# A change to a kernel

A Trainium2 kernel in Tile. Each change is traced through the code before it is run; then its result is given, and at the end why.

## The inputs

From the reference program:

~~~python
kernel_name = 'mk_gnn_preln_d4_gnn_r8_0e4945'
~~~

The reference program's inputs, by name, type and shape:

~~~text
x: float32 [12500, 128]
src: int32 [200000]
dst: int32 [200000]
edge_attr_3: float32 [200000, 3]
edge_attr_64: float32 [200000, 64]
edge_weight1: float32 [200000, 1]
L0_gnn_W: float32 [128, 128]
L0_gnn_att_src: float32 [128]
L0_gnn_att_dst: float32 [128]
L0_gnn_bias: float32 [128]
L0_gnn_We: float32 [64, 128]
L0_gnn_be: float32 [128]
L1_gnn_Wq: float32 [128, 128]
L1_gnn_bq: float32 [128]
L1_gnn_Wk: float32 [128, 128]
L1_gnn_bk: float32 [128]
L1_gnn_Wv: float32 [128, 128]
L1_gnn_bv: float32 [128]
L1_gnn_We1: float32 [128, 1]
L1_gnn_be1: float32 [128]
L1_gnn_We2: float32 [8, 128]
L1_gnn_be2: float32 [8]
L1_gnn_Wo: float32 [128, 128]
L1_gnn_bo: float32 [128]
L1_gnn_ln_g: float32 [128]
L1_gnn_ln_b: float32 [128]
L2_gnn_W: float32 [128, 128]
L2_gnn_b: float32 [128]
L3_gnn_W_self: float32 [128, 128]
L3_gnn_W_neigh: float32 [128, 128]
L3_gnn_b: float32 [128]
L3_gnn_gamma: float32 [128]
L3_gnn_beta: float32 [128]
~~~

## The kernel

This version passes the check below. Parts that the changes do not touch are left out, as marked.

~~~python
import math
from contextlib import ExitStack
import numpy as np
import concourse.bacc as bacc
import concourse.bass as bass
import concourse.tile as tile
from concourse import mybir
from concourse._compat import with_exitstack
from concourse.bass_utils import run_bass_kernel_spmd
F32 = mybir.dt.float32
I32 = mybir.dt.int32
BF16 = mybir.dt.bfloat16
F16 = mybir.dt.float16
AF = mybir.ActivationFunctionType
OP = mybir.AluOpType
AX = mybir.AxisListType
PE = mybir.EngineType.PE
DVE = mybir.EngineType.DVE
ACT = mybir.EngineType.Activation
SP = mybir.EngineType.SP
PSUM = bass.MemoryType.PSUM
DRAM = bass.MemoryType.DRAM
P = 128
D = 128
N = 12500
NB = (N + P - 1) // P
NP = NB * P
NFULL = N // P
NREST = N - NFULL * P
E = 200000
R = 1600
RC = -(-R // P)
H = 8
HD = D // H
ED = D + H + 1
PARTS = 2
PART = STORED = F16
SCALE = 4096.0
G = 4
W = 2 * G
NT = -(-((E + NB * (P - 1)) // P) // W) * W
NG = NT // G
IC = -(-NT // P)
NW = -(-E // (G * P))
TB = 16
NS = NB * TB
OV = 56
NV = (NS + OV) // W
SV = NS // W
ROW = D + 5
FEW = 16
SPLIT = 36 * P
CLASSES = 2 * FEW
COLS = (SPLIT // FEW, (NP - SPLIT) // FEW)
LATE = 155
BELOW = 2
BUCKETS = NB * CLASSES
BC = -(-BUCKETS // P)
AT_ONCE = 4
ZB = 7
KEY_BITS = 0x30000000
NOWHERE = NP
GROUPS = [(b, min(b + 4, NB)) for b in range(0, NB, 4)]
# ... lines 64 to 70 stand in the diff
    return [(b, min(b + 4, hi)) for b in range(lo, hi, 4)]
def chunk_sign(c, level):
    if level < 17:
        return 1 if c == RC - 1 or (c >> (level - 15)) & 1 else -1
    if level == 17:
        return 1 if c == RC - 1 or 4 <= c < 8 else -1
    return 1 if c >= 8 else -1
IN_RANGE = "the chip computes it as a count over the first 97 blocks"
class Net:
    def __init__(self, tc, a, out):
        self.tc, self.nc, self.a, self.out = tc, tc.nc, a, out
        self.banks = 1
    def rows(self, v, n, parts=P):
        return bass.AP(tensor=v.tensor, offset=v.offset, ap=[[0, parts], [1, n]])
    def column(self, v, n):
        return bass.AP(tensor=v.tensor, offset=v.offset, ap=[[1, n], [1, 1]])
    def transposed(self, psum, out, in_, n):
        m = in_.shape[1]
        p = self.bank(psum)[:, :P]
        self.nc.tensor.transpose(p[:m, :n], in_, self.ident[:n, :n])
        self.nc.vector.tensor_copy(out, p[:m, :n])
    def bank(self, psum):
        return psum.tile([P, 512 * self.banks], F32, name="bank", bufs=2)
    def constants(self, pool, temp, psum):
        nc, a = self.nc, self.a
        ij = pool.tile([P, P], I32, name="ij")
        nc.gpsimd.iota(ij, pattern=[[1, P]], base=0, channel_multiplier=-1)
        self.ident = pool.tile([P, P], F32, name="ident")
        nc.vector.tensor_scalar(self.ident, ij, 0.0, None, op0=OP.is_equal)
        self.iota = pool.tile([P, P], F32, name="iota")
        nc.gpsimd.iota(self.iota, pattern=[[1, P]], base=0, channel_multiplier=0,
                       allow_small_or_imprecise_dtypes=True)
        self.lane = pool.tile([P, 1], F32, name="lane")
        nc.gpsimd.iota(self.lane, pattern=[[0, 1]], base=0, channel_multiplier=1,
                       allow_small_or_imprecise_dtypes=True)
        self.ones = pool.tile([P, P], F32, name="ones")
        nc.vector.memset(self.ones, 1.0)
        self.iotab = pool.tile([P, P], BF16, name="iotab")
        nc.vector.tensor_copy(self.iotab, self.iota)
        self.eps = pool.tile([P, 1], F32, name="eps")
        nc.vector.memset(self.eps, 1e-5)
        self.w0 = pool.tile([P, D + 2], F32, name="w0")
        nc.sync.dma_start(self.w0[:, :D], a["L0_gnn_W"])
        att = temp.tile([P, 2], F32, name="att")
        nc.sync.dma_start(att[:, 0:1], self.column(a["L0_gnn_att_src"], D))
        nc.sync.dma_start(att[:, 1:2], self.column(a["L0_gnn_att_dst"], D))
        w0t = temp.tile([P, P], F32, name="w0t")
        self.transposed(psum, w0t, self.w0[:, :D], D)
        p = self.bank(psum)
        nc.tensor.matmul(p[:, :2], w0t, att, start=True, stop=True)
        nc.vector.tensor_copy(self.w0[:, D:], p[:, :2])
        self.bias0 = pool.tile([P, D], F32, name="bias0")
        nc.sync.dma_start(self.bias0, self.rows(a["L0_gnn_bias"], D))
    def later_constants(self, pool, temp, psum):
        nc, a = self.nc, self.a
        def row(name, key, n=D):
            t = pool.tile([P, n], F32, name=name)
            nc.sync.dma_start(t, self.rows(a[key], n))
            return t
        def col(name, key):
            t = pool.tile([P, 1], F32, name=name)
            nc.sync.dma_start(t, self.column(a[key], D))
            return t
        def weight(name, key, out=None, flip=True):
            shape = a[key].shape
            raw = temp.tile([P, D], F32, name="raw", bufs=2)
            nc.sync.dma_start(raw[:shape[0], :shape[1]], a[key])
# ... lines 138 to 260 left out
    def sort_constants(self, pool):
# ... lines 262 to 280 left out
        for c in range(RC):
            sign = float(np.prod([chunk_sign(c, level) for level in range(15, 19)]))
# ... lines 283 to 298 left out
    def store_rows(self, flat, t):
        nc = self.nc
        whole = (RC - 1) * P
        nc.sync.dma_start(bass.AP(tensor=flat.tensor, offset=flat.offset, ap=[[P, P], [P * P, RC - 1], [1, P]]),
                          t[:, :RC - 1, :])
        nc.sync.dma_start(bass.AP(tensor=flat.tensor, offset=flat.offset + whole * P,
                                  ap=[[P, R - whole], [1, P]]), t[:R - whole, RC - 1, :])
    def load_rows(self, t, flat):
        nc = self.nc
        whole = (RC - 1) * P
        nc.sync.dma_start(t[:, :RC - 1, :],
                          bass.AP(tensor=flat.tensor, offset=flat.offset, ap=[[P, P], [P * P, RC - 1], [1, P]]))
        nc.sync.dma_start(t[:R - whole, RC - 1, :],
                          bass.AP(tensor=flat.tensor, offset=flat.offset + whole * P, ap=[[P, R - whole], [1, P]]))
# ... lines 313 to 323 left out
    def pack_buckets(self, key, own, other, more):
# ... lines 325 to 330 left out
        nc.vector.tensor_scalar(more, own, float(COLS[0]), float(FEW), op0=OP.is_ge, op1=OP.mult)
# ... lines 332 to 339 left out
    def unpack_buckets(self, own, other, more, key):
# ... lines 341 to 347 left out
        nc.vector.scalar_tensor_tensor(other, other, float(FEW), more, op0=OP.mult, op1=OP.add)
        nc.vector.tensor_scalar(more, more, float(FEW), float(SPLIT - FEW), op0=OP.is_ge, op1=OP.mult)
        nc.vector.tensor_tensor(other, other, more, op=OP.add)
    def sort(self, work, psum, keys, aux=None):
        nc = self.nc
        at, ax = 0, 0
        def flat(t):
            return t.rearrange("p c e -> p (c e)")
        def exchange(pieces, rest=(), both=True):
            nonlocal at
            k, o = flat(keys[at]), flat(keys[1 - at])
            if aux:
                mask, first = self.bank(psum), self.bank(psum)
                swap = work.tile([P, RC * P // 2], F32, name="swap")
                v = flat(aux[ax])
# ... lines 363 to 395 left out
        def turn(dst, src, level):
            for c0 in range(0, RC, 4):
# ... lines 398 to 400 left out
                for j in range(n):
                    c = c0 + j
                    cols = flat(src)[:, c * P:c * P + rows]
# ... lines 404 to 414 left out
                else:
                    nc.scalar.activation(flat(dst)[:, c0 * P:c0 * P + rows], p[:, 0, :rows], AF.Copy)
# ... lines 417 to 463 left out
    def items(self, pool, keep, psum, name, own, first):
# ... lines 465 to 483 left out
        nc.vector.tensor_scalar(low, self.lane, float(P), None, op0=OP.mult)
# ... lines 485 to 487 left out
        nc.vector.scalar_tensor_tensor(row[:NB, :], row[:NB, :], float(P), inside[:NB, :], op0=OP.mult, op1=OP.add)
# ... lines 489 to 493 left out
        nc.vector.memset(start[:, NB:], float(E))
# ... lines 495 to 523 left out
        tiles = keep.tile([1, NT], I32, name=f"tiles{name}")
        pw = psum.tile([P, IC, 2], F32, name="pw")
        for c0 in range(0, NT, 512):
            m = min(512, NT - c0)
# ... lines 528 to 530 left out
            nc.vector.tensor_scalar(ti[:nb, :], ti[:nb, :], cols[:nb, 0:1], None, op0=OP.is_ge)
# ... lines 532 to 537 left out
        nc.vector.tensor_scalar(blk, pw[:, :, 0], float(P), None, op0=OP.mult)
# ... lines 539 to 541 left out
        nc.vector.tensor_scalar(at, at, add[:, 0:1], float(R - 1), op0=OP.add, op1=OP.min)
# ... lines 543 to 545 left out
    def fill(self, pool, psum, name, pairs, own, other, idx, place, extra=None, lanes=None):
        nc = self.nc
        _, blk, rows = pairs
        for c in range(IC):
            m = min(P, NT - c * P)
# ... lines 551 to 577 left out
    def one_hot(self, pool, place, bufs=3):
# ... lines 579 to 582 left out
    def turned(self, psum, pool, hot, bufs=2):
# ... lines 584 to 590 left out
    def add_to_blocks(self, psum, acc, hot, values, blocks, n, bufs=4):
# ... lines 592 to 618 left out
    def count_of(self, pool, on, n):
        t = pool.tile([1, 1], I32, name="count")
        self.nc.vector.tensor_scalar(t, on[0:1, :], float(n), None, op0=OP.mult)
# ... lines 622 to 646 left out
    def bucket_starts(self, work, take, keys, firsts, shifted, lanes, places, over):
# ... lines 648 to 687 left out
        nc.vector.scalar_tensor_tensor(row, row, float(P), inside, op0=OP.mult, op1=OP.add)
# ... lines 689 to 739 left out
    def buckets(self, work, psum, table, lanes, place, finish, classes=CLASSES, zb=ZB):
# ... lines 741 to 800 left out
    def sum_again(self, work, psum, acc, table, bins, over):
        nc = self.nc
        idx, place, tiles = bins
        count = self.count_of(work, over, NT)
# ... lines 805 to 824 left out
    def windows(self, pool, psum, dram, lists, own, other, rel, ownf, otherf, size, count, lanes):
# ... lines 826 to 839 left out
        nc.vector.tensor_scalar(base, p[:, :RC], float(NP - P - 1), None, op0=OP.min)
        based = dram.tile([1, RC * P], F32, name=f"based{size}")
        nc.sync.dma_start(bass.AP(tensor=based.tensor, offset=based.offset, ap=[[1, P], [P, RC], [1, 1]]),
                          base[:, :, None])
        line = pool.tile([1, count], F32, name="line")
        nc.sync.dma_start(line, bass.AP(tensor=based.tensor, offset=based.offset, ap=[[count * size, 1], [size, count]]))
# ... lines 846 to 848 left out
        for i, e in enumerate((P - 1, (E - 1) % P)):
            nc.vector.tensor_sub(far[:, i, :], ownf[:, :, e], base)
            nc.vector.tensor_scalar(valid[:, i, :], ownf[:, :, e], float(NOWHERE), None, op0=OP.is_lt)
        nc.vector.tensor_scalar(far, far, float(P), None, op0=OP.is_ge)
        nc.vector.tensor_mul(far, far, valid)
        some = pool.tile([P, 2 + len(PREP)], F32, name="somefar")
        nc.vector.tensor_reduce(some[:, 0:1], far.rearrange("p a c -> p (a c)"), axis=AX.X, op=OP.add)
        last = (NW - LATE) * G - 1
        nc.vector.scalar_tensor_tensor(some[:, 1:2], ownf[:, last // P, P - 1:], float(SPLIT),
                                       self.ident[:, last % P:last % P + 1], op0=OP.is_ge, op1=OP.mult)
        for i, (_, hi) in enumerate(PREP):
            row = min(2 * after_step(hi), NW) * G
            if hi == NB or row >= NW * G:
                nc.vector.memset(some[:, 2 + i:3 + i], 0.0)
            else:
                nc.vector.scalar_tensor_tensor(some[:, 2 + i:3 + i], ownf[:, row // P, 0:1], float(hi * P),
                                               self.ident[:, row % P:row % P + 1], op0=OP.is_lt, op1=OP.mult)
        p = self.bank(psum)
        nc.tensor.matmul(p[:, :2 + len(PREP)], self.ones, some, start=True, stop=True)
        nc.vector.tensor_scalar(self.found[size], p[:, 0:2], 0.5, None, op0=OP.is_gt)
        nc.vector.tensor_reduce(self.soon, p[:, 2:2 + len(PREP)], axis=AX.X, op=OP.max)
# ... lines 870 to 875 left out
        nc.vector.tensor_scalar(none, ownf[:, RC - 1, :], float(NOWHERE), -1000.0, op0=OP.is_ge, op1=OP.mult)
# ... lines 877 to 906 left out
    def source_tiles(self, pool, psum, bufs, short, oblocks, obases, keys, shifted, values, firsts, lanes, lengths):
        nc = self.nc
        flat = [t.rearrange("p c e -> p (c e)") for t in bufs]
        idx, place, length = flat[0].bitcast(I32), flat[3], flat[1]
# ... lines 911 to 913 left out
        f, below = flat[0][:, :R], flat[1].bitcast(BF16)[:, :R]
# ... lines 915 to 928 left out
        nc.vector.tensor_scalar(on, self.lane, float(NB), None, op0=OP.is_lt)
# ... lines 930 to 938 left out
        nc.vector.tensor_scalar(plus, part[:, 2:3], float(P), None, op0=OP.mult)
        nc.vector.tensor_scalar(later, self.lane, float(2 * TB), None, op0=OP.is_ge)
        nc.vector.tensor_scalar(more, self.lane, -2.0 * TB, float(P), op0=OP.add, op1=OP.mult)
# ... lines 942 to 958 left out
        nc.vector.scalar_tensor_tensor(start, count, float(P), inside, op0=OP.mult, op1=OP.add)
# ... lines 960 to 962 left out
        nc.vector.tensor_scalar(over, over, -float(TB * P - P + 1), 0.0, op0=OP.add, op1=OP.max)
# ... lines 964 to 975 left out
        nc.vector.tensor_scalar(take, self.iota, ends[:, 0:1], None, op0=OP.is_ge)
        nc.vector.tensor_scalar(past, self.iota, ends[:, 1:2], None, op0=OP.is_ge)
# ... lines 978 to 984 left out
        nc.vector.tensor_scalar(past[:, 0:1], ends[:, 0:1], -float(P), float(3 * TB * P), op0=OP.mult, op1=OP.add)
# ... lines 986 to 996 left out
        nc.vector.tensor_scalar(blk, p[:, RC:], -1.0, float(P), op0=OP.add, op1=OP.mult)
# ... lines 998 to 1018 left out
        for t, flat in ((short, lanes), (far, lengths)):
            nc.sync.dma_start(flat.rearrange("(c p) e -> p c e", p=P), t)
# ... lines 1021 to 1032 left out
    def source_pairs(self, pool, key, sown, sother):
        nc = self.nc
        first = pool.tile([P, RC], F32, name="firstp")
        with self.tc.tile_pool(name="unpack", bufs=1) as work:
# ... lines 1037 to 1042 left out
            nc.vector.memset(first, float(NOWHERE))
# ... lines 1044 to 1047 left out
    def pair_lists(self, pool, psum, name, own, other, first, *more):
        idx = pool.tile([P, NT], I32, name=f"idx{name}")
        place = pool.tile([P, NT], F32, name=f"place{name}")
# ... lines 1051 to 1055 left out
    def layer0_table(self, dram, pool, work, psum, acc, x):
# ... lines 1057 to 1066 left out
        for c0, c1 in CHUNKS:
            k = c1 - c0
            self.layernorm_stats(work, ln, c0, c1, x[:, c0:c1, :])
            for lo, hi in groups(c0, c1):
# ... lines 1071 to 1076 left out
            at = slice(c0, c1)
# ... lines 1078 to 1083 left out
            for b in range(c0, c1, 7):
# ... lines 1085 to 1091 left out
            nc.scalar.dma_start(tb_view[:, at, :], tb[:, at, :])
            nc.vector.tensor_max(own, own, acc[:, at, D + 3])
            nc.vector.tensor_mul(acc[:, at, :D + 1], acc[:, at, :D + 1], own[:, :, None].to_broadcast([P, k, D + 1]))
            nc.vector.memset(acc[:, at, D + 1:ROW], 0.0)
            yield None
        ends = work.tile([P, 4], F32, name="ends")
        both = asd.rearrange("p b c -> p c b")
        nc.vector.tensor_reduce(ends[:, 0:2], both, axis=AX.X, op=OP.max)
        nc.vector.tensor_reduce(ends[:, 2:4], both, axis=AX.X, op=OP.min)
        nc.vector.tensor_scalar(ends[:, 2:4], ends[:, 2:4], -1.0, None, op0=OP.mult)
        most = self.spread_max(work, psum, ends)
        least = pool.tile([P, 1], F32, name="least")
        nc.vector.tensor_scalar(least, most[:, 2:3], -1.0, None, op0=OP.mult)
        far = work.tile([P, 2], F32, name="far")
        nc.vector.tensor_max(far, most[:, 0:2], most[:, 2:4])
        wide = pool.tile([P, 1], F32, name="wide")
        nc.vector.tensor_add(wide, far[:, 0:1], far[:, 1:2])
        nc.vector.tensor_scalar(wide, wide, 60.0, None, op0=OP.is_gt)
        yield asd, least, wide
    def layer0_edges(self, work, psum, acc, lists, background, prep):
        nc = self.nc
        idx, place, mask, blocks, bases = lists
        n = D + 2
        self.banks = 2
        steps = background(psum)
        pts = psum.tile([P, 4, W, 3], F32, name="pt", bufs=1)
        for s in range(-(-NW // 2)):
            lo, two = s * W, min(2, NW - 2 * s)
            m = two * G
            rows = work.tile([P, W, ROW], F32, name="rows", bufs=5)
            for j in range(m):
                self.gather(rows[:, j, :], self.hw, idx, lo + j)
            lane = work.tile([P, W * P], BF16, name="lanes", bufs=3)
            nc.sync.dma_start(lane[:, :m * P], self.rows(self.dlanes[lo:lo + m, :], m * P))
            near = work.tile([P, 2, 3], BF16, name="near", bufs=4)
            for i, v in enumerate(self.blocks_of(bases, 2 * s, two, [SP], NP - P - 1)):
                nc.sync.dma_start(near[:, i, :], self.tb[bass.ds(v, P), :])
            b = self.blocks_of(blocks, 2 * s, two, [DVE], NB - 2)
            mine = work.tile([P, W, P], BF16, name="mine", bufs=2)
            nc.vector.tensor_scalar(mine.rearrange("p g e -> p (g e)")[:, :m * P], lane[:, :m * P], self.lane, None,
                                    op0=OP.is_equal)
            pt = pts[:, s % 4]
            for j in range(m):
                nc.tensor.matmul(pt[:, j, :], mine[:, j, :], near[:, j // G, :], start=True, stop=True)
            w = work.tile([P, W], F32, name="weight", bufs=3)
            nc.vector.tensor_reduce(w[:, :m], pt[:, :m, :], axis=AX.X, op=OP.add)
            nc.vector.tensor_mul(w[:, :m], w[:, :m], rows[:, :m, D + 2])
            nc.vector.tensor_max(w[:, :m], w[:, :m], rows[:, :m, D + 3])
            minus = work.tile([P, W], F32, name="minus", bufs=3)
            nc.vector.tensor_scalar(minus[:, :m], w[:, :m], -1.0, None, op0=OP.mult)
            nc.vector.reciprocal(rows[:, :m, D + 1], w[:, :m])
            hot = work.tile([P, W, P], F32, name="weights", bufs=2)
            for j in range(m):
                at = place[:, lo + j:lo + j + 1]
                if j % G < 3:
                    off = work.tile([P, P], BF16, name="off", bufs=8)
                    nc.scalar.activation(off, self.iotab, AF.Abs, bias=at, scale=-1.0)
                    nc.scalar.activation(hot[:, j, :], off, AF.Relu, bias=w[:, j:j + 1], scale=minus[:, j:j + 1])
                else:
                    nc.vector.tensor_scalar(hot[:, j, :], self.iota, at, w[:, j:j + 1], op0=OP.is_equal, op1=OP.mult)
            p = psum.tile([P, 2, n], F32, name="psum", bufs=2)
            for i in range(two):
                for j in range(i * G, i * G + G):
                    nc.tensor.matmul(p[:, i, :], hot[:, j, :], rows[:, j, :n], start=j % G == 0, stop=j % G == G - 1)
                d = acc[:, bass.ds(b[i], 2), :n]
                for h in range(2):
                    nc.vector.scalar_tensor_tensor(d[:, h, :], p[:, i, :], mask[:, 2 * s + i, h:h + 1], d[:, h, :],
                                                   op0=OP.mult, op1=OP.add)
            next(steps, None)
            if s % 3 == 1:
                next(steps, None)
            prep(s)
        for _ in steps:
            pass
        self.banks = 1
    def layer0_wide(self, pool, acc, asd, least, wide, edges):
        nc, tc = self.nc, self.tc
        m, n = ROW, D + 1
        nc.vector.tensor_max(wide, wide, self.sparse)
        once = self.count_of(pool, wide, 1)
        with tc.tile_pool(name="l01", bufs=1) as work, tc.tile_pool(name="ps01", bufs=1, space=PSUM) as psum, \
                tc.For_i(0, once, 1):
            dbins = self.pair_lists(work, psum, "d", *edges)
            tiles = dbins[2]
            top = work.tile([P, NB], F32, name="top")
            nc.vector.tensor_scalar(top, asd[:, :, 0], least, None, op0=OP.subtract)
            with tc.For_i(0, NT, G) as lo:
                i, q = self.tiles_at(work, dbins, lo)
                rows = work.tile([P, G, m], F32, name="rows")
                for j in range(G):
                    self.gather(rows[:, j, :], self.hw, i, j)
                over = work.tile([P, G], F32, name="over")
                nc.vector.tensor_scalar(over, rows[:, :, D + 4], least, None, op0=OP.subtract)
                spread = work.tile([P, G, P], F32, name="spread")
                p = psum.tile([P, G, P], F32, name="pspread")
                for j in range(G):
                    nc.vector.tensor_scalar(spread[:, j, :], self.iota, q[:, j:j + 1],
                                            over[:, j:j + 1], op0=OP.is_equal, op1=OP.mult)
                    nc.tensor.transpose(p[:, j, :], spread[:, j, :], self.ident)
                peak = work.tile([P, G], F32, name="peak")
                nc.vector.tensor_reduce(peak, p, axis=AX.X, op=OP.max)
                blocks = self.blocks_of(tiles, lo, G, [DVE])
                for j in range(G):
                    d = top[:, bass.ds(blocks[j], 1)]
                    nc.vector.tensor_max(d, d, peak[:, j:j + 1])
            at = work.tile([P, NB, 2], F32, name="at")
            nc.vector.tensor_copy(at[:, :, 0], asd[:, :, 1])
            nc.vector.tensor_scalar(top, top, least, None, op0=OP.add)
            nc.vector.tensor_add(top, top, asd[:, :, 1])
            nc.vector.scalar_tensor_tensor(at[:, :, 1], top, 0.2, top, op0=OP.mult, op1=OP.max)
            own = work.tile([P, NB], F32, name="ownv")
            nc.vector.tensor_add(own, asd[:, :, 0], asd[:, :, 1])
            nc.vector.scalar_tensor_tensor(own, own, 0.2, own, op0=OP.mult, op1=OP.max)
            nc.vector.tensor_sub(own, own, at[:, :, 1])
            nc.scalar.activation(own, own, AF.Exp)
            nc.sync.dma_start(acc[:, :, :m], self.hw.rearrange("(b p) d -> p b d", p=P))
            nc.vector.tensor_mul(acc[:, :, :n], acc[:, :, :n], own[:, :, None].to_broadcast([P, NB, n]))
            nc.vector.memset(acc[:, :, n:m], 0.0)
            v = work.tile([P, G, n + 1], F32, name="weighted")
            nc.vector.memset(v[:, :, n:], 1.0)
            with tc.For_i(0, NT, G) as lo:
                i, q = self.tiles_at(work, dbins, lo)
                rows = work.tile([P, G, m], F32, name="rows")
                for j in range(G):
                    self.gather(rows[:, j, :], self.hw, i, j)
                blocks = self.blocks_of(tiles, lo, G, [DVE, PE])
                hot = self.one_hot(work, q, bufs=1)
                mine = self.turned(psum, work, hot, bufs=1)
                p = psum.tile([P, G, 2], F32, name="pat")
                for j in range(G):
                    nc.tensor.matmul(p[:, j, :], mine[:, j, :],
                                     at[:, bass.ds(blocks[j], 1), :].rearrange("p a c -> p (a c)"),
                                     start=True, stop=True)
                z = work.tile([P, G], F32, name="z")
                nc.vector.tensor_add(z, p[:, :, 0], rows[:, :, D + 4])
                nc.vector.scalar_tensor_tensor(z, z, 0.2, z, op0=OP.mult, op1=OP.max)
                nc.vector.tensor_sub(z, z, p[:, :, 1])
                nc.vector.tensor_scalar_min(z, z, 61.0)
                w = work.tile([P, G], F32, name="w")
                nc.scalar.activation(w, z, AF.Exp)
                for j in range(G):
                    nc.scalar.activation(v[:, j, :n], rows[:, j, :n], AF.Copy, scale=w[:, j:j + 1])
                self.add_to_blocks(psum, acc, hot, v, blocks, n + 1, bufs=1)
    def layer1_tables(self, work, psum, acc, ln, views):
        nc = self.nc
# ... lines 1237 to 1243 stand in the diff
            rden = work.tile([P, STEP], F32, name="rden", bufs=2)
            nc.vector.reciprocal(rden, acc[:, c0:c1, D])
            for b in range(k):
# ... lines 1247 to 1256 stand in the diff
                for j in range(n):
                    h = work.tile([P, D], F32, name="h", bufs=2)
                    nc.scalar.activation(h, x[:, lo + j, :], AF.Relu, bias=ln[1][:, c0 + lo + j:c0 + lo + j + 1],
                                         scale=ln[0][:, c0 + lo + j:c0 + lo + j + 1])
# ... lines 1261 to 1267 stand in the diff
                    p = bank()[:, :3 * D]
                    nc.tensor.matmul(p, self.onesb, self.parts, start=True, stop=False)
                    nc.tensor.matmul(p, ht[:, j, :], self.qkv, start=False, stop=True)
                    nc.scalar.activation(q[:, j, 0, :], p[:, :D], AF.Copy)
# ... lines 1272 to 1278 stand in the diff
    def cutoff(self, cut, turns, length):
        nc = self.nc
        nc.vector.tensor_scalar(turns, length, 0.1, None, op0=OP.mult)
        nc.vector.tensor_copy(cut, turns)
        nc.vector.scalar_tensor_tensor(cut, cut, -10.0, length, op0=OP.mult, op1=OP.add)
        nc.scalar.activation(cut, cut, AF.Sin, scale=math.pi / 10.0)
        nc.vector.tensor_mul(cut, cut, cut)
        nc.vector.tensor_scalar(cut, cut, -1.0, 1.0, op0=OP.mult, op1=OP.add)
        nc.vector.scalar_tensor_tensor(cut, length, 5.0, cut, op0=OP.is_lt, op1=OP.mult)
    def attention(self, work, psum, kvt, qd, acc, weighted, lists, length, cut, every):
        nc = self.nc
        idx, place, void, oblocks, obases = lists
        lengths, lanes = self.by_tile
        state = [{} for _ in range(NV)]
        wide = [P, W, H]
        pbs = psum.tile([P, 2, W, 2, H], F32, name="pb")
        def at(g):
            return slice(g * W, g * W + W)
        def spread(t, g):
            return bass.AP(tensor=t.tensor, offset=t.offset + g * W * P, ap=[[0, P], [1, W * P]])
        def load(g):
            s = state[g]
            s["near"] = work.tile([P, W * P], F32, name="near", bufs=3)
            nc.sync.dma_start(s["near"], spread(lengths, g))
            s["lanes"] = work.tile([P, W * P], F16, name="lanes", bufs=4)
            nc.sync.dma_start(s["lanes"], spread(lanes, g))
        def query(g):
            s = state[g]
            if g >= SV:
                q = work.tile([P, W, 2 * D], F16, name="queries", bufs=2)
                for j, base in enumerate(self.blocks_of(obases, (g - SV) * W, W, [SP], NP - P)):
                    nc.sync.dma_start(q[:, j, :], qd[bass.ds(base, P), :])
                s["query"] = [q[:, j, :] for j in range(W)]
            elif g % 2 == 0:
                q = work.tile([P, 2 * D], F16, name="query", bufs=3)
                b = g * W // TB
                nc.sync.dma_start(q, qd[b * P:b * P + P, :])
                s["query"] = [q] * W
            else:
                s["query"] = state[g - 1]["query"]
        def take(g):
            s = state[g]
            s["rows"] = [work.tile([P, G, 2 * D], F32, name="rows", bufs=10) for _ in range(W // G)]
            for j in range(W):
                self.gather(s["rows"][j // G][:, j % G, :], kvt, idx, g * W + j)
        def near(g):
            t = state[g]["near"]
            nc.scalar.activation(t, t, AF.Tanh, bias=self.be1, scale=self.we1)
        def mine(g):
            s = state[g]
            s["mine"] = []
            for i in range(W // G):
                t = work.tile([P, G, P], F16, name="mine", bufs=4)
                nc.vector.tensor_scalar(t.rearrange("p g e -> p (g e)"), s["lanes"][:, i * G * P:(i + 1) * G * P],
                                        self.lane, None, op0=OP.is_equal)
                s["mine"].append(t)
        def hot(g, i):
            s = state[g]
            t = work.tile([P, G, P], F32, name=f"hot{i}", bufs=2)
            p = place[:, g * W + i * G:g * W + (i + 1) * G]
            if i == 0:
                off = work.tile([P, G, P], BF16, name="off", bufs=2)
                for j in range(G):
                    nc.scalar.activation(off[:, j, :], self.iotab, AF.Abs, bias=p[:, j:j + 1], scale=-1.0)
                nc.scalar.activation(t, off, AF.Relu, bias=self.ones[:, 0:1], scale=-1.0)
            else:
                nc.vector.tensor_tensor(t, self.iotap[:, None, :].to_broadcast([P, G, P]),
# ... lines 1346 to 1363 left out
        def logits(g):
# ... lines 1365 to 1376 left out
            nc.vector.tensor_mul(lg, lg, cut[:, c, None].to_broadcast(wide))
# ... lines 1378 to 1426 left out
    def attend(self, work, psum, kvt, q, acc, v, idx, place, length, cut, void, near, lanes, tiles, lo, top=None,
# ... lines 1428 to 1462 left out
        nc.vector.tensor_mul(lg, lg, cut[:, :, None].to_broadcast([P, G, H]))
# ... lines 1464 to 1482 left out
    def layer1_edges(self, pool, kvt, qd, acc, lists, length, cut, slength, pairs, background):
# ... lines 1484 to 1488 left out
        nc.vector.memset(every, -1e30)
        with tc.tile_pool(name="l1a", bufs=1) as work, tc.tile_pool(name="ps11", bufs=1, space=PSUM) as psum:
# ... lines 1491 to 1493 left out
            with tc.manual_schedule():
                steps = background(work, lambda: both[:, 1, :])
                for i, _ in enumerate(self.attention(work, psum, kvt, qd, acc, weighted, lists, length, cut, every)):
# ... lines 1497 to 1509 left out
        nc.vector.tensor_scalar(near, near, -60.0, None, op0=OP.is_ge)
# ... lines 1511 to 1515 left out
        count = self.count_of(pool, far, NT)
        shift = pool.tile([P, H], F32, name="shift")
        with tc.For_i(0, once, 1), ExitStack() as stack:
            nc.vector.memset(acc, 0.0)
            nc.vector.memset(every, -1e30)
            tlengths, tlanes = self.by_tile
            with tc.tile_pool(name="l1p", bufs=1) as lists1, tc.tile_pool(name="ps14", bufs=1, space=PSUM) as psum:
                tlength = lists1.tile([P, NT], F32, name="tlength")
                idx, place, tiles = self.pair_lists(lists1, psum, "s", *self.source_pairs(lists1, *pairs), (slength, tlength, tlengths), tlanes)
                tcut = lists1.tile([P, NT], F32, name="tcut")
                tvoid = lists1.tile([P, NT], F32, name="tvoid")
                nc.vector.tensor_scalar(tcut, place, -1.0, float(P - 1), op0=OP.mult, op1=OP.add)
                nc.vector.tensor_max(tcut, tcut, place)
                nc.vector.tensor_scalar(tvoid, tcut, float(P - 1), -1e30, op0=OP.is_gt, op1=OP.mult)
                self.cutoff(tcut, lists1.tile([P, NT], I32, name="turns"), tlength)
# ... lines 1531 to 1535 left out
            def again(work, psum, lo, **more):
# ... lines 1537 to 1539 left out
                p, n, c, u = (work.tile([P, G], F32, name=f"{name}a") for name in ("place", "length", "cut", "void"))
# ... lines 1541 to 1548 left out
            with tc.tile_pool(name="ps13", bufs=1, space=PSUM) as psum:
                with tc.For_i(0, NT, G) as lo:
# ... lines 1551 to 1554 left out
            with tc.tile_pool(name="ps13", bufs=1, space=PSUM) as psum:
                with tc.For_i(0, NT, G) as lo:
# ... lines 1557 to 1563 left out
    def layer1_out(self, x, ln, acc, eps):
        nc, tc = self.nc, self.tc
        with tc.tile_pool(name="l1c", bufs=2) as work, tc.tile_pool(name="ps13", bufs=2, space=PSUM) as psum:
            nc.vector.tensor_copy(self.outdeg, acc[:, :, D + H])
            rden = work.tile([P, NB, H], F32, name="rden", bufs=1)
            ln2 = self.layernorm(work, "inner")
            for c0, c1 in CHUNKS:
                nc.vector.tensor_add(rden[:, c0:c1, :], acc[:, c0:c1, D:D + H],
                                     eps[:, None, :].to_broadcast([P, c1 - c0, H]))
                nc.vector.reciprocal(rden[:, c0:c1, :], rden[:, c0:c1, :])
                inner = work.tile([P, CHUNK, D], F32, name="inner")
                for lo, hi in groups(c0, c1):
# ... lines 1576 to 1579 left out
                    nc.vector.tensor_mul(o[:, :k].rearrange("p g (h d) -> p g h d", h=H),
                                         acc[:, lo:hi, :D].rearrange("p g (h d) -> p g h d", h=H),
                                         rden[:, lo:hi, :, None].to_broadcast([P, k, H, HD]))
# ... lines 1583 to 1594 left out
                self.layernorm_stats(work, ln2, c0, c1, inner)
                for lo, hi in groups(c0, c1):
# ... lines 1597 to 1602 left out
                yield c0, c1
# ... lines 1604 to 1608 left out
        taken, groups_in, per = 0, NV * W // G, TB // G
# ... lines 1610 to 1643 left out
    def layer2_table(self, dram, pool, x, acc, chunks):
# ... lines 1645 to 1647 left out
        with tc.tile_pool(name="l20", bufs=1) as work:
            ln, scaled = self.layernorm(work), self.layernorm(work, "scaled")
            for c0, c1 in chunks:
# ... lines 1651 to 1655 left out
                self.layernorm_stats(work, ln, c0, c1, x[:, c0:c1, :])
                self.scale(scaled, ln, c0, c1, dinv)
                for lo, hi in groups(c0, c1):
# ... lines 1659 to 1685 left out
    def layer2_out(self, x, acc, y, dinv):
        nc, tc = self.nc, self.tc
        y_view = y.rearrange("(b p) d -> p b d", p=P)
        with tc.tile_pool(name="l2o", bufs=2) as work, tc.tile_pool(name="ps23", bufs=2, space=PSUM) as psum:
            by = work.tile([P, NB], F32, name="by", bufs=1)
            nc.vector.tensor_scalar(by, dinv, 1.0 / SCALE, None, op0=OP.mult)
            for c0, c1 in CHUNKS:
                more = work.tile([P, CHUNK, D], F32, name="more", bufs=3)
                nc.sync.dma_start(more[:, :c1 - c0], y_view[:, c0:c1, :])
                for lo, hi in groups(c0, c1):
# ... lines 1696 to 1709 left out
                yield c0, c1
    def layer3_table(self, dram, keep, x, chunks):
# ... lines 1712 to 1720 left out
        with tc.tile_pool(name="l3t", bufs=1) as pool, tc.tile_pool(name="ps3t", bufs=1, space=PSUM) as psum:
# ... lines 1722 to 1730 left out
            for c0, c1 in chunks:
                self.layernorm_stats(pool, ln, c0, c1, x[:, c0:c1, :])
                self.scale(table_ln, ln, c0, c1)
                for lo, hi in groups(c0, c1):
# ... lines 1735 to 1739 left out
    def late_sums(self, keep, work, psum, table, lists):
# ... lines 1741 to 1747 left out
        nc.vector.tensor_scalar(slot, slot, float(low), float(low), op0=OP.max, op1=OP.subtract)
# ... lines 1749 to 1811 left out
                    p = psum.tile([P, 512], F32, name="py").rearrange("p (b e) -> p b e", e=P)
# ... lines 1813 to 1817 left out
                    p = psum.tile([P, 512], F32, name="py")[:, :k * P].rearrange("p (b e) -> p b e", e=P)
# ... lines 1819 to 1825 left out
                p = psum.tile([P, 512], F32, name="py")[:, :COLS[0]]
# ... lines 1827 to 1851 left out
            mult = pool.tile([P, 1], F32, name="mult")
# ... lines 1853 to 1894 left out
def gnn(ctx: ExitStack, tc: tile.TileContext, a, out):
    nc = tc.nc
    net = Net(tc, a, out)
    dram = ctx.enter_context(tc.tile_pool(name="dram", bufs=1, space=DRAM))
    keep = ctx.enter_context(tc.tile_pool(name="keep", bufs=1))
    net.spare = dram.tile([1, G * P], F32, name="spare")
    net.spare16 = dram.tile([1, G * P], F16, name="spare16")
    net.indeg = keep.tile([P, NB], F32, name="indeg")
    net.outdeg = keep.tile([P, NB], F32, name="outdeg")
# ... lines 1904 to 1908 left out
    bufs = [late.tile([P, RC, P], F32, name=f"list{i}") for i in range(5)]
    flat = [t.rearrange("p c e -> p (c e)") for t in bufs]
# ... lines 1911 to 1917 left out
    net.load_x = load_x
    def rows(name, dtype):
        return dram.tile([R, P], dtype, name=name)
    net.found = {n: keep.tile([P, 2], F32, name=f"found{n}") for n in (G, W)}
    net.sparse = net.found[G][:, 0:1]
    net.early = keep.tile([P, 1], F32, name="early")
    net.soon = keep.tile([P, 1], F32, name="soon")
    with tc.tile_pool(name="x00", bufs=1, side="right") as xpool, tc.tile_pool(name="bin", bufs=1) as pool, \
# ... lines 1926 to 1941 left out
        nc.tensor.matmul(count, net.ones, some, start=True, stop=True)
        nc.vector.tensor_scalar(some, count, 0.5, None, op0=OP.is_gt)
        unsorted = net.count_of(pool, some, 1)
        with tc.tile_pool(name="dsort", bufs=1) as more, tc.For_i(0, unsorted, 1):
            keys = [more.tile([P, RC, P], F32, name=f"keyd{i}") for i in range(2)]
            net.pack(keys[0], own, other)
            *_, (key, _) = net.sort(more, psum, keys)
            net.unpack(own, other, key)
        net.store_rows(down, own)
        net.store_rows(dother, other)
        dfirst = keep.tile([P, RC], F32, name="dfirst")
        nc.vector.memset(dfirst, float(NOWHERE))
        nc.vector.tensor_copy(dfirst[:, :RC - 1], own[:, :RC - 1, 0])
        nc.vector.tensor_copy(dfirst[:R - (RC - 1) * P, RC - 1:], own[:R - (RC - 1) * P, RC - 1, 0:1])
        edges = down, dother, dfirst
        lists = (dlist.tile([P, R], I32, name="idxd"), dlist.tile([P, R], F32, name="placed"),
                 dlist.tile([P, NW, 2], F32, name="mask"), dlist.tile([1, NW], I32, name="firstb"),
                 dlist.tile([1, NW], I32, name="based"))
        net.dlanes = rows("dlanes", BF16)
        with tc.tile_pool(name="l00", bufs=1) as work, tc.tile_pool(name="ps00", bufs=1, space=PSUM) as psum2:
            table = net.layer0_table(dram, dlist, work, psum2, acc, x)
            scores = None
            for _ in net.windows(work, psum, dram, lists, own, other, falls, bufs[3], bufs[4], G, NW,
                                 net.dlanes):
                scores = next(table, None) or scores
            for more in table:
                scores = more or scores
            asd, least, wide = scores
            nc.vector.tensor_max(net.early, net.found[G][:, 0:1], net.found[G][:, 1:2])
    late_lists = [dram.tile(shape, dtype, name=f"late{i}") for i, (shape, dtype) in enumerate(
        (([P, LATE * G], I32), ([P, LATE * G], F32), ([P, LATE, 2], F32), ([1, LATE], I32)))]
    for t, f in zip(late_lists, (lists[0][:, (NW - LATE) * G:NW * G], lists[1][:, (NW - LATE) * G:NW * G],
                                 lists[2][:, NW - LATE:, :], lists[3][:, NW - LATE:])):
        nc.sync.dma_start(t, f)
    dbins = tuple(dram.tile(shape, dtype, name=f"far{i}")
                  for i, (shape, dtype) in enumerate((([P, NT], I32), ([P, NT], F32), ([1, NT], I32))))
    net.sbins = tuple(dram.tile(shape, dtype, name=f"fars{i}")
                      for i, (shape, dtype) in enumerate((([P, NT], I32), ([P, NT], F32), ([1, NT], I32))))
    net.by_place = tuple(dram.tile([P, NT], F32, name=f"byplace{i}") for i in range(3))
    sown, sother, slength = rows("sown", I32), rows("sother", I32), rows("slength", F32)
    skeys, firsts = dram.tile([R + 1, P], I32, name="skeys"), dram.tile([1, R], F32, name="firsts_")
    shifted, shiftedl = (bass.AP(tensor=t.tensor, offset=t.offset, ap=[[1, n * P], [1, 1]])
                         for t, n in ((skeys, R + 1), (slength, R)))
    net.by_tile = dram.tile([NT, P], F32, name="lengths"), dram.tile([NT, P], F16, name="slanest")
    oblocks, obases = (late.tile([1, OV], I32, name=name) for name in ("oblocks", "obases"))
    sort_pool = sort_open.enter_context(tc.tile_pool(name="ssort", bufs=1, side="right"))
    keys, aux = bufs[:2], bufs[2:4]
    short = sort_pool.tile([P, RC, P], F16, name="shortt")
    def background(psum):
        own, other = keys[1].bitcast(I32), aux[1].bitcast(I32)
        net.load_edges(own, a["src"], NOWHERE)
        net.load_edges(other, a["dst"], 0)
        net.pack_buckets(keys[0], own, other, aux[0].bitcast(I32))
        net.load_edges(aux[0], a["edge_weight1"], 0.0)
        yield from net.later_constants(keep, sort_pool, psum)
        for r in net.sort(sort_pool, psum, keys, aux):
            if r:
                key, length = r
            yield
        net.store_rows(skeys, key.bitcast(I32))
        net.store_rows(slength, length)
        nc.sync.dma_start(skeys[R:R + 1, :], key[R - (RC - 1) * P - 1:R - (RC - 1) * P, RC - 1, :].bitcast(I32))
        whole = (RC - 1) * P
        nc.sync.dma_start(bass.AP(tensor=firsts.tensor, offset=firsts.offset, ap=[[1, P], [P, RC - 1], [1, 1]]),
                          key[:, :RC - 1, 0:1])
        nc.sync.dma_start(bass.AP(tensor=firsts.tensor, offset=firsts.offset + whole, ap=[[1, R - whole], [1, 1]]),
                          key[:R - whole, RC - 1, 0:1])
# ... lines 2009 to 2014 stand in the diff
    views = tuple(t.rearrange("(b p) d -> p b d", p=P) for t in (kvt, qd, xd))
    xd_view = views[2]
    ln = net.layernorm(late)
    with tc.tile_pool(name="l02", bufs=1) as work, tc.tile_pool(name="ps02", bufs=2, space=PSUM) as psum:
        tables = net.layer1_tables(work, psum, acc, ln, views)
# ... lines 2020 to 2026 stand in the diff
            pass
    sort_open.close()
    net.layer0_wide(dlist, acc, asd, least, wide, edges)
    nc.vector.tensor_copy(net.indeg, acc[:, :, D + 1])
    nc.vector.tensor_max(wide, wide, net.soon)
    once = net.count_of(dlist, wide, 1)
    with tc.tile_pool(name="l1t", bufs=1) as work, tc.tile_pool(name="ps10", bufs=1, space=PSUM) as psum, \
            tc.For_i(0, once, 1):
        for _ in net.layer1_tables(work, psum, acc, ln, views):
            pass
    dopen.close()
    slists = flat[0].bitcast(I32), flat[3], flat[4].bitcast(BF16)[:, :NT]
    lengthst, cut = flat[1], flat[2]
    pairs = skeys[:R, :], sown, sother
    eps = late.tile([P, H], F32, name="eps8")
    lanes = dram.tile([BC * P, P], F16, name="lanes")
    places = dram.tile([P, BC, P], F32, name="places")
# ... lines 2044 to 2051 stand in the diff
    net.iotac = xpool.tile([P, max(COLS)], F16, name="iotac")
    nc.gpsimd.iota(net.iotac, pattern=[[1, max(COLS)]], base=0, channel_multiplier=0,
                   allow_small_or_imprecise_dtypes=True)
    x = xpool.tile([P, NB, D], F32, name="x")
    for lo, hi in CHUNKS:
        nc.scalar.dma_start(x[:, lo:hi, :], xd_view[:, lo:hi, :])
    zt, dinv = net.layer2_table(dram, late, x, acc, net.layer1_out(x, ln, acc, eps))
    y = net.layer2_edges(dram, zt, acc, edges, dbins, (*slists[:2], oblocks), pairs, lanes, places, over,
                         [flat[1], flat[2]])
    table = net.layer3_table(dram, xpool, x, net.layer2_out(x, acc, y, dinv))
    lateopen.close()
    accopen.close()
    net.layer3(ctx.enter_context(tc.tile_pool(name="l3y", bufs=1)), x, table, dbins, lanes, places, late_lists)
INPUTS = [
    "x", "src", "dst", "edge_weight1",
    "L0_gnn_W", "L0_gnn_att_src", "L0_gnn_att_dst", "L0_gnn_bias",
    "L1_gnn_Wq", "L1_gnn_bq", "L1_gnn_Wk", "L1_gnn_bk", "L1_gnn_Wv", "L1_gnn_bv",
    "L1_gnn_We1", "L1_gnn_be1", "L1_gnn_We2", "L1_gnn_be2", "L1_gnn_Wo", "L1_gnn_bo",
    "L1_gnn_ln_g", "L1_gnn_ln_b",
    "L2_gnn_W", "L2_gnn_b",
    "L3_gnn_W_self", "L3_gnn_W_neigh", "L3_gnn_b", "L3_gnn_gamma", "L3_gnn_beta",
]
def kernel(**inputs):
    nc = bacc.Bacc("TRN2", target_bir_lowering=False, num_devices=1)
    arrays, aps = {}, {}
    for name in INPUTS:
        v = np.ascontiguousarray(inputs[name])
        arrays[f"in_{name}"] = v
        aps[name] = nc.dram_tensor(f"in_{name}", v.shape, mybir.dt.from_np(v.dtype), kind="ExternalInput").ap()
    out = nc.dram_tensor("out_0", (N, D), F32, kind="ExternalOutput").ap()
    with tile.TileContext(nc) as tc:
        gnn(tc, aps, out)
    r = run_bass_kernel_spmd(nc, [arrays], core_ids=[0])
    return np.asarray(r.results[0]["out_0"])
~~~

## The check

Each version is built for the chip and then run in the instruction-level simulator with its race detector on. The run must end, and the outputs must be finite and agree with the reference within bounds. A version can fail by a data race, a semaphore race, a deadlock, NaN or inf, wrong values, a read of memory that it has not written, or a refusal by the build. The simulator fills memory that was never written with NaN and refuses most reads of bytes that still belong to an earlier tile. Tile gives a tile its slot at its first write; tiles of one tag take their slots in the order in which the code first writes them, while other ready work may be reordered; a deadlock over slots is found when the kernel is built.

## Change 1, to the kernel above

~~~diff
--- before.py
+++ after.py
@@ -64,7 +64,7 @@
 CHUNK = 14
 CHUNKS = [(b, b + CHUNK) for b in range(0, NB, CHUNK)]
 STEP = 7
-PREP = [(b, b + STEP) for b in range(0, NB, STEP)]
+PREP = [(b, b + STEP) for b in range(0, NB - STEP, STEP)] + [(NB - STEP, NB - 3), (NB - 3, NB)]
 def after_step(hi):
     return min(-(-NW // 2), int(NW * math.sqrt(min(1.0, hi * P / N)) / 2) + 3)
 def groups(lo, hi):
@@ -1237,7 +1237,7 @@
         kv_view, q_view, xd_view = views
         bank = lambda: psum.tile([P, 4 * D], F32, name="prep", bufs=1)
         for c0, c1 in PREP:
-            yield c0
+            yield c1
             k = c1 - c0
             x = work.tile([P, STEP, D], F32, name="x", bufs=2)
             self.load_x(x, c0, c1)
@@ -1247,10 +1247,10 @@
                 nc.vector.scalar_tensor_tensor(x[:, b, :], acc[:, c0 + b, :D], rden[:, b:b + 1], x[:, b, :],
                                                op0=OP.mult, op1=OP.add)
                 if b % 3 == 2:
-                    yield c0
+                    yield c1
             nc.scalar.dma_start(xd_view[:, c0:c1, :], x)
             self.layernorm_stats(work, ln, c0, c1, x)
-            yield c0
+            yield c1
             for lo in range(0, k, 4):
                 n = min(4, k - lo)
                 p = bank()
@@ -1261,7 +1261,7 @@
                     nc.tensor.transpose(p[:, j * P:(j + 1) * P], h, self.ident)
                 ht = work.tile([P, 4, P], F32, name="ht", bufs=2)
                 nc.scalar.activation(ht[:, :n].rearrange("p j e -> p (j e)"), p[:, :n * P], AF.Copy)
-                yield c0
+                yield c1
                 kv = work.tile([P, 4, 2 * D], F32, name="kv", bufs=1)
                 q = work.tile([P, 4, 2, D], F16, name="qparts", bufs=1)
                 for j in range(n):
@@ -1272,7 +1272,7 @@
                     nc.vector.tensor_sub(q[:, j, 1, :], p[:, :D], q[:, j, 0, :])
                     nc.scalar.activation(kv[:, j, :], p[:, D:], AF.Copy)
                     if j % 2:
-                        yield c0
+                        yield c1
                 at = slice(c0 + lo, c0 + lo + n)
                 nc.sync.dma_start(kv_view[:, at, :], kv[:, :n, :])
                 nc.sync.dma_start(q_view[:, at, :], q[:, :n].rearrange("p b h d -> p b (h d)"))
@@ -2009,6 +2009,10 @@
         yield
         yield from net.source_tiles(sort_pool, psum, bufs, short, oblocks, obases, skeys[:R, :], shifted, shiftedl,
                                     firsts, net.by_tile[1], net.by_tile[0])
+        net.cutoff(flat[2], flat[4].bitcast(I32), flat[1])
+        yield
+        nc.vector.tensor_scalar(flat[4].bitcast(BF16)[:, :NT], flat[3], float(P), -1e30, op0=OP.is_ge, op1=OP.mult)
+        yield
     xd = dram.tile([NP, D], F32, name="xd")
     kvt = dram.tile([NP, 2 * D], F32, name="kvt")
     qd = dram.tile([NP, 2 * D], F16, name="qd")
@@ -2020,7 +2024,7 @@
         due = [next(tables)]
         def prep(s):
             for _ in range(2):
-                if due and s >= after_step(due[0] + STEP) and due[0] + STEP < NB:
+                if due and s >= after_step(due[0]) and due[0] < NB:
                     due[:] = [v for v in [next(tables, None)] if v is not None]
         net.layer0_edges(work, psum, acc, lists, background, prep)
         for _ in tables:
@@ -2044,8 +2048,6 @@
     def background(work, take):
         yield from net.bucket_starts(work, take, skeys[:R, :], firsts, shifted, lanes, places, over)
     with tc.tile_pool(name="lg", bufs=1) as pool:
-        net.cutoff(cut, flat[4].bitcast(I32), lengthst)
-        nc.vector.tensor_scalar(slists[2], slists[1], float(P), -1e30, op0=OP.is_ge, op1=OP.mult)
         nc.vector.tensor_copy(eps, net.layer1_edges(pool, kvt, qd, acc, (*slists, oblocks, obases), lengthst, cut,
                                                     slength, pairs, background))
     xpool = ctx.enter_context(tc.tile_pool(name="x", bufs=1))
~~~

### Trace

1. The hunks in order.
- PREP: thirteen ranges of seven blocks, then `(NB - STEP, NB - 3)` and `(NB - 3, NB)`. It feeds `windows`, `self.soon` and `layer1_tables`.
- `layer1_tables`: every `yield c0` becomes `yield c1`. Its tiles `x`, `rden`, `ht`, `kv`, `qparts` and PSUM tag `prep` keep their declarations.
- `background`: appends `net.cutoff(flat[2], flat[4].bitcast(I32), flat[1])` and the mask written into `flat[4].bitcast(BF16)[:, :NT]`, with two yields.
- `prep`: the test uses `due[0]` as the end of the range, no longer `due[0] + STEP`.
- Before `layer1_edges`: the same two computations are removed.

2. The constants. N = 12500 gives NB = 98 and NP = 12544. `range(0, 91, 7)` gives starts 0, 7, ..., 84, so the thirteenth pair is (84, 91), followed by (91, 95) and (95, 98). These cover 98 blocks with no gap. The lengths are seven thirteen times, then 4, then 3. The old list had fourteen pairs, all of length 7, since 98 = 14 · 7. PREP now has fifteen entries.

3. Does `windows` still fit? `some` is `[P, 2 + len(PREP)]`, now 17 columns, and the matmul writes `p[:, :17]`, inside one bank. NW = ceil(200000 / 512) = 391. For hi = 95, hi·P/N = 0.9728, its root 0.9863, 391 · 0.9863 / 2 = 192.8, so `after_step` gives 195. Then row = min(390, 391) · 4 = 1560, below NW·G = 1564, so column 12 and lane 24 are read, both inside RC = 13 and 128. For hi = 98, `hi == NB` takes the memset. Every column of `some` is written.

4. Does the scheduling test keep its meaning? Previously c0 + STEP equalled c1 for every range, so the old test and `after_step(due[0])` agree on the thirteen full ranges. For (91, 95), 95 < 98 admits it once s ≥ 195; s runs 0 to 195. The last range has due[0] = 98 and waits for `for _ in tables`. The accumulation of trip s = 195 precedes `prep(s)` in the code, and edges that arrive later than expected set `soon` through step 3's column. This place is sound.

5. First trip of `layer1_tables`, (0, 7): k = 7. `x` is `[P, STEP, D]` = [128, 7, 128], and `rden = work.tile([P, STEP], F32, name="rden", bufs=2)` is [128, 7]. `nc.vector.reciprocal(rden, acc[:, c0:c1, D])` reads [128, 7]. `nc.scalar.dma_start(xd_view[:, c0:c1, :], x)` stores [128, 7, 128] into [128, 7, 128]. Shapes agree. A middle trip, (49, 56), is the same.

6. Trip (91, 95): k = 4. The body of `load_x` is left out, so whether it slices x by c1 − c0 is not visible. Next, `rden` is still [128, 7], while `acc[:, 91:95, D]` is [128, 4]. The reciprocal has an output of seven elements per partition and an input of four. Is there a line that narrows either one? The declaration of `rden`, the reciprocal and `for b in range(k):` follow one another as printed, and neither `rden` nor `x` is rebound between. No slice closes it.

7. The same trip continued: `nc.scalar.dma_start(xd_view[:, c0:c1, :], x)` has a destination of [128, 4, 128], 512 elements per partition, and a source of [128, 7, 128], 896. Again no `[:, :k]` appears. On (95, 98) the counts are 3 against 7 and 384 against 896. Neither 7 against 4 nor 7 against 3 is a broadcast. The per-block loop over `range(k)` and the `groups` of `range(0, k, 4)` with n = 4 or 3 do adapt; the two whole-tile operands do not.

8. Is the trip certainly traced? Each full range takes nine yields, so where the trace reaches (91, 95) depends on the pace of `prep`, but `for _ in tables` drains the generator while the kernel is built, whatever the data. The fallback under `tc.For_i(0, once, 1)` traces the same generator again, and its body is also emitted. The mismatch is therefore met at build on every input.

9. How would it surface? An elementwise instruction gives one output per input element. The Trainium skill says, for Vector writes, that the count must match the destination pattern exactly, and that a program writing fewer or more elements than promised hangs. An operand pair of 7 and 4 is thus no legal form, and a copy of 896 elements into 512 has no meaning. The operand shapes are static, so a refusal when the instruction is created is the expected surface.

10. The moved cutoff. NT = 1664 and RC·P = 1664, so `flat[1]`, `flat[2]` and `flat[4]` fit. `source_tiles` names `idx, place, length = flat[0].bitcast(I32), flat[3], flat[1]`, and the calls follow `yield from net.source_tiles(...)`, so length and place come from the same buffers as `lengthst` and `slists[1]`. `turns` in `flat[4]` is read by `cutoff` before the BF16 mask overwrites it, and Tile orders that overlap. `for _ in steps: pass` ensures both calls are emitted before `layer1_edges`. `flat[4]` was the `bufs[4]` work area of `windows`, already complete in code order. The interior of `source_tiles` is mostly left out, but nothing printed reads `flat[2]` or `flat[4]` between the new place and the old one. The vector and scalar operands are SBUF and of the same kinds as before.

11. Weighing. The cutoff move, the `soon` columns and the `prep` test hold on the printed lines. The short ranges do not: the reciprocal at (91, 95) has seven outputs for four inputs, and the following store has the same fault. It is deterministic and lies in instruction construction, ahead of any simulated race or value. The version is expected to be refused at build over operand shapes, first at `reciprocal(rden, acc[:, c0:c1, D])` unless the unseen `load_x` meets it sooner.

Verdict before the run: the build refuses it (chance of passing: 4 in 100).

### Result

The version was refused by the build.

~~~text
AssertionError: reciprocal free size mismatch: AP[0] has 7 elements per partition, AP[1] has 4 elements per partition
  line 2029, in gnn: net.layer0_edges(work, psum, acc, lists, background, prep)
  line 1163, in layer0_edges: prep(s)
  line 2028, in prep: due[:] = [v for v in [next(tables, None)] if v is not None]
  line 1245, in layer1_tables: nc.vector.reciprocal(rden, acc[:, c0:c1, D])
~~~

## Trying a fix

Steps 6 and 7 found it: AP[0]'s 7 elements are `rden`, AP[1]'s 4 are `acc[:, 91:95, D]` on the PREP entry (91, 95). The repair must narrow `rden` and `x` to `k` where declared, which also covers the store, `load_x`, `layernorm_stats` and (95, 98).

~~~diff
--- before.py
+++ after.py
@@ -1240,7 +1240,7 @@
             yield c1
             k = c1 - c0
-            x = work.tile([P, STEP, D], F32, name="x", bufs=2)
+            x = work.tile([P, STEP, D], F32, name="x", bufs=2)[:, :k, :]
             self.load_x(x, c0, c1)
-            rden = work.tile([P, STEP], F32, name="rden", bufs=2)
+            rden = work.tile([P, STEP], F32, name="rden", bufs=2)[:, :k]
             nc.vector.reciprocal(rden, acc[:, c0:c1, D])
             for b in range(k):
~~~

The reciprocal becomes 4 against 4 and 3 against 3, and the store 512 and 384 elements on both sides. Allocation sizes, tags and buffer counts stay the same. The remaining risks are the left-out bodies of `load_x` and `layernorm_stats`, which now receive a slice of 7, 4 or 3 blocks, and the moved cutoff, which has not been run yet. The printed lines support both, so a pass is likely. Chance of passing: 84 in 100.

The patched version passed the check.

The run confirms that the slices close the refusal at (91, 95), that (95, 98), which the refused build never reached, builds as well, and that the moved cutoff passes with them; it was not run on a chip. No run tested the `x` slice or the cutoff alone. The patch cures the fault and gives up no part of the change. "must narrow" at the declaration is too strong: `[:, :k]` at each use would also serve. "The printed lines support both" goes too far for `load_x`: its body is left out and no printed line bears on it, so only the run shows that it takes the shorter slices.

## Why change 1 failed

The rule that decides the case, equal free sizes for a reciprocal's output and input, comes from the message itself. Before the change all fourteen ranges were `(b, b + STEP)`, so a tile of `STEP` columns used whole always met an equal slice of `acc`. Nothing in the body had to follow `k`.

On a chip. The build refuses this version, so no program exists and nothing reaches a chip.

The trace in hindsight. The forecast of the trace was right. Step 6 decided it, by finding no slice on `rden`; step 8 made it certain. Steps 2, 3 and 4 hold on a recount: the ranges, 17 columns, row 1560 and `after_step(95)` of 195.

Step 6 left `load_x` open, as its body is left out; the result settles it for (91, 95), since the build went past that call to the reciprocal. Step 8 left open where the short range is met; it was in `prep`, before the drain. `after_step(91)` is 191, and nine yields separate the first yield of (84, 91) from that of (91, 95). At two per trip from s = 191, the ninth `next` falls in s = 195, and the second `next` of that trip enters the reciprocal.

Step 7's second fault, 896 elements into 512, was never reached by a run. The patched version does not have it, because `x` is sliced. Step 10 rested partly on left-out lines of `source_tiles`; the patched version keeps the moved cutoff and passes.

To carry over. When a change makes the ranges of a loop uneven, check each tile of fixed width used whole in the body against every length that a range can have, beside every operand sliced by `c0:c1`.
